# A change to a kernel

A Trainium2 kernel in Tile for eight cores. Each change is traced through the code before it is run; then its result is given, and at the end why.

## The inputs

From the reference program:

~~~python
kernel_name = 'mk_decoder_postln_d1_seqx_r8_cc8c5e'
~~~

The reference program's inputs, by name, type and shape, before any split over the cores:

~~~text
x: bfloat16 [32, 64, 256]
ctx_2048: bfloat16 [32, 64, 256]
L0_attn_w_project: bfloat16 [768, 256]
L0_attn_w_out: bfloat16 [256, 256]
L0_xattn_Wq: bfloat16 [64, 64]
L0_xattn_bq: bfloat16 [64]
L0_xattn_Wk: bfloat16 [64, 64]
L0_xattn_bk: bfloat16 [64]
L0_xattn_Wv: bfloat16 [64, 64]
L0_xattn_bv: bfloat16 [64]
L0_xattn_Wo: bfloat16 [64, 64]
L0_xattn_bo: bfloat16 [64]
L0_ffn_w1: bfloat16 [1024, 256]
L0_ffn_b1: bfloat16 [1024]
L0_ffn_ln_g: bfloat16 [1024]
L0_ffn_ln_b: bfloat16 [1024]
L0_ffn_w2: bfloat16 [256, 1024]
L0_ffn_b2: bfloat16 [256]
~~~

## The kernel

This version passes the check below.

~~~python
import math
import numpy as np
import ml_dtypes
import concourse.bass as bass
import concourse.tile as tile
from concourse import mybir
F32 = mybir.dt.float32
BF = mybir.dt.bfloat16
F16 = mybir.dt.float16
ACT = mybir.ActivationFunctionType
ALU = mybir.AluOpType
AX = mybir.AxisListType
EPS = 1e-5
MAGIC = 1536.0
WMAGIC = 192.0
SH = ("core_a", "core_b", "hbm")
def input_shard_spec():
    return {"x": (SH, None, None), "ctx_2048": (SH, None, None)}
def _consts():
    a = np.zeros((128, 192), np.float32)
    a[:, 0:128] = np.eye(128)
    k = np.arange(128) % 64
    a[:, 128:192] = np.where(k[:, None] > np.arange(64)[None, :], -1e9, 0.0)
    c = np.zeros((128, 512), np.float32)
    kc = 8
    inv = 1.0 / 10000.0 ** (np.arange(0, kc, 2, dtype=np.float32) / kc)
    f = np.arange(256, dtype=np.float32)[:, None] * inv[None, :].astype(np.float32)
    pos = np.concatenate([f, f], axis=-1)
    cos, sin = np.cos(pos).T, np.sin(pos).T
    c[:, 0:256] = np.tile(np.concatenate([cos, sin, cos, sin]), (4, 1))
    c[:, 256:512] = np.tile(np.concatenate([cos, cos, sin, sin]), (4, 1))
    R = np.zeros((8, 8), np.float32)
    for i in range(4):
        R[i, i + 4] = -1.0
        R[i + 4, i] = 1.0
    I8 = np.eye(8, dtype=np.float32)
    e = np.zeros((64, 640), np.float32)
    for h in range(8):
        for blk, (mq, mk) in enumerate([(I8, I8), (R, I8), (I8, R), (R, R)]):
            e[8 * h:8 * h + 8, 32 * h + 8 * blk:32 * h + 8 * blk + 8] = mq.T
            e[8 * h:8 * h + 8, 256 + 32 * h + 8 * blk:256 + 32 * h + 8 * blk + 8] = mk.T
    e[:, 512:576] = np.eye(64)
    e[:, 576:640] = np.eye(64)
    return [v.astype(ml_dtypes.bfloat16) for v in (a, c, e)]
def _constf():
    c = np.zeros((128, 4), np.float32)
    par = (np.arange(128) // 16) % 2
    c[:, 0] = par == 0
    c[:, 1] = par == 1
    c[:, 2] = -0.5
    return c
FLOOR = 1e-5 * math.sqrt(EPS)
def kernel(tc, ins, outs):
    nc = tc.nc
    out = outs[0][:, :, :]
    ins = {k: v[tuple(slice(None) for _ in v.shape)] for k, v in ins.items()}
    V, S, G, PE = nc.vector, nc.scalar, nc.gpsimd, nc.tensor
    ca, cc_, ce = _consts()
    ca_d = nc.inline_tensor(ca, name="kconst_a")
    cc_d = nc.inline_tensor(cc_, name="kconst_c")
    ce_d = nc.inline_tensor(ce, name="kconst_e")
    cf_d = nc.inline_tensor(_constf(), name="kconst_f")
    with tc.sbuf_pool(name="wp", bufs=1) as wp, \
         tc.sbuf_pool(name="work", bufs=2) as wk:
        def sb(name, shape, dt=BF):
            return wp.tile(shape, dt, name=name)
        ring = [0]
        def psS(dt=F32, n=1024, k=None):
            if k is None:
                k = ring[0] % 3
                ring[0] += 1
            return pools[0].tile([128, n], dt, name="psS%d" % k, tag="S%d" % k, bufs=1)
        def psm(shape, dt=F32, tag="M"):
            return pools[0].tile(shape, dt, name="ps" + tag, tag=tag, bufs=1)
        pools = [None]
        xs = sb("xs", [128, 2, 256])
        wpj = sb("wpj", [128, 6, 256])
        wou = sb("wou", [128, 2, 256])
        ca = sb("ca", [128, 192])
        ct = sb("ct", [128, 512])
        ce = sb("ce", [64, 640])
        cf = sb("cf", [128, 4], F32)
        cx = sb("cx", [128, 2, 256])
        wq = sb("wq", [64, 4, 64])
        bi = sb("bi", [64, 4])
        w1 = sb("w1", [128, 8, 256])
        w2 = sb("w2", [128, 2, 1024])
        b1z = sb("b1z", [128, 1024])
        lg = sb("lg", [128, 1024])
        lb = sb("lb", [128, 1024])
        b2 = sb("b2", [128, 256])
        SP = nc.sync
        wpv = ins["L0_attn_w_project"].rearrange("(c p) d -> p c d", p=128)
        SP.dma_start(out=ca[:], in_=ca_d[:, :])
        S.dma_start(out=wpj[:, 0:4], in_=wpv[:, 0:4])
        SP.dma_start(out=xs[:], in_=ins["x"].flatten_outer_dims().rearrange("(p q) d -> q p d", q=128))
        S.dma_start(out=wpj[:, 4:6], in_=wpv[:, 4:6])
        nc.scalar.preload_act_table_set("natural_log_exp_and_others")
        SP.dma_start(out=cf[:], in_=cf_d[:, :])
        SP.dma_start(out=ce[:], in_=ce_d[:, :])
        SP.dma_start(out=wou[:], in_=ins["L0_attn_w_out"].rearrange("(c p) d -> p c d", p=128))
        SP.dma_start(out=cx[:], in_=ins["ctx_2048"].flatten_outer_dims().rearrange("(p q) d -> q p d", q=128))
        SP.dma_start(out=ct[:], in_=cc_d[:, :])
        SP.dma_start(out=w1[:], in_=ins["L0_ffn_w1"].rearrange("(c p) d -> p c d", p=128))
        SP.dma_start(out=w2[:], in_=ins["L0_ffn_w2"].rearrange("(c p) d -> p c d", p=128))
        for i, n in ((1, "Wk"), (0, "Wq"), (2, "Wv"), (3, "Wo")):
            G.dma_start(out=wq[:, i, :], in_=ins["L0_xattn_" + n])
        with nc.allow_non_contiguous_dma(reason="bias columns"):
            for i, n in ((1, "bk"), (0, "bq"), (2, "bv"), (3, "bo")):
                G.dma_start(out=bi[:, i:i + 1], in_=ins["L0_xattn_" + n].unsqueeze(1))
        ident, maskn = ca[:, 0:128], ca[:, 128:192]
        trq, trk = ct[:, 0:256], ct[:, 256:512]
        eqk = [ce[:, 0:256], ce[:, 256:512]]
        dup64 = ce[:, 512:640]
        mh = cf[:, 2:3]
        vab = sb("vab", [128, 2, 2, 16, 17])
        wxT = sb("wxT", [128, 2, 2, 256])
        wbd = sb("wbd", [128, 2, 128])
        dz = [sb("dz%d" % p, [128, 128]) for p in range(2)]
        v9 = [sb("v9_%d" % p, [128, 2, 2, 8, 9]) for p in range(2)]
        onesf = sb("onesf", [128, 128], F32)
        wrm = sb("wrm", [128, 512])
        V.memset(wrm[:], 0.0)
        V.memset(vab[:], 0.0)
        for p in range(2):
            V.memset(vab[0:64, p, 0, :, 16:17], 1.0)
            V.memset(vab[64:128, p, 1, :, 16:17], 1.0)
        V.memset(wxT[:], 0.0)
        V.memset(wbd[:], 0.0)
        for p in range(2):
            G.memset(v9[p][:, :, :, :, 8:9], 1.0)
        G.memset(b1z[:].bitcast(F32), 0.0)
        G.memset(onesf[:], 1.0)
        for p in range(2):
            G.memset(dz[p][:], 0.0)
        SP.dma_start(out=b1z[0:1, :], in_=ins["L0_ffn_b1"].unsqueeze(0))
        SP.dma_start(out=lg[:], in_=ins["L0_ffn_ln_g"].partition_broadcast(128))
        SP.dma_start(out=lb[:], in_=ins["L0_ffn_ln_b"].partition_broadcast(128))
        SP.dma_start(out=b2[:], in_=ins["L0_ffn_b2"].partition_broadcast(128))
        xT = [sb("xT%d" % p, [128, 2, 128]) for p in range(2)]
        wpT = sb("wpT", [128, 2, 768])
        woT = sb("woT", [128, 2, 256])
        qT = [[sb("qT%d%d" % (p, e), [128, 2, 128]) for e in range(2)] for p in range(2)]
        kT = [sb("kT%d" % p, [128, 2, 128]) for p in range(2)]
        PT = [sb("PT%d" % p, [128, 4, 4, 64]) for p in range(2)]
        rc = sb("rc", [128, 96], F32)
        rcs = rc[:, 0:32].rearrange("p (a h o) -> p a h o", a=2, o=1)
        rcx = rc[:, 32:96].rearrange("p (a b t h o) -> p a b t h o", a=2, b=2, t=2, o=1)
        x1 = [sb("x1_%d" % p, [128, 256]) for p in range(2)]
        sts = {}
        def masks(p):
            sts[p] = [psm([128, 256], tag="B%d" % j) for j in range(4)]
            for j in range(4):
                PE.matmul(sts[p][j][:].rearrange("k (a q) -> k a q", a=4), ident,
                          maskn.unsqueeze(1).to_broadcast([128, 4, 64]), start=True, stop=False, skip_group_check=True)
        def trans4(dst, src):
            for dh in range(2):
                for c in range(2):
                    PE.transpose(dst[:, dh, c * 128:(c + 1) * 128], src[:, c, dh * 128:(dh + 1) * 128], ident)
        def x_trans(p, dst):
            for dh in range(2):
                PE.transpose(dst[:, dh, :], xs[:, p, dh * 128:(dh + 1) * 128], ident)
            V.tensor_copy(xT[p][:], dst)
        def proj(p, o_, b0):
            for c in range(2):
                for dh in range(2):
                    PE.matmul(o_[:, c, :], wpT[:, dh, b0 + c * 128:b0 + (c + 1) * 128], xT[p][:, dh, :], start=dh == 0, stop=dh == 1)
        def proj_v(p, o_):
            for dh in range(2):
                PE.matmul(o_, xT[p][:, dh, :], wpT[:, dh, 512:768], start=dh == 0, stop=dh == 1)
            cp = V.tensor_copy if p == 0 else S.copy
            cp(vab[0:64, p, 0, :, 0:16], o_[0:64].rearrange("q (h c) -> q h c", c=16))
            cp(vab[64:128, p, 1, :, 0:16], o_[64:128].rearrange("q (h c) -> q h c", c=16))
        def scores(p):
            for c in range(2):
                for par in range(2):
                    for bb in range(2):
                        for j in range(4):
                            o = (c * 2 + par) * 64
                            PE.matmul(sts[p][j][64 * bb:64 * bb + 64, o:o + 64],
                                      kT[p][32 * j:32 * j + 32, c, 64 * bb:64 * bb + 64],
                                      qT[p][par][32 * j:32 * j + 32, c, 64 * bb:64 * bb + 64],
                                      start=False, stop=True, skip_group_check=True)
            for j in range(4):
                S.activation(PT[p][:, j].rearrange("k a q -> k (a q)"), sts[p][j][:], ACT.Exp, scale=0.25)
        def layernorm(o, s, nm):
            st6 = wk.tile([128, 6], F32, name=nm + "_st")
            mv = wk.tile([128, 2], F32, name=nm + "_mv")
            ve = wk.tile([128, 1], F32, name=nm + "_ve")
            rs = wk.tile([128, 1], F32, name=nm + "_rs")
            V.bn_stats(st6[:], s)
            V.bn_aggr(mv[:], st6[:])
            V.tensor_scalar(ve[:], mv[:, 1:2], EPS, None, ALU.add)
            G.tensor_tensor(rs[:], ve[:], mh, ALU.pow)
            yield
            V.tensor_scalar(o, s, mv[:, 0:1], rs[:], ALU.subtract, ALU.mult)
            return mv, rs
        def self_tail(p, tags="MMM"):
            o = psm([128, 16, 17], tag=tags[0])
            for h in range(16):
                c, j, par = h // 8, (h % 8) // 2, h % 2
                for bb in range(2):
                    PE.matmul(o[64 * bb:64 * bb + 64, h], PT[p][:, j, c * 2 + par, :], vab[:, p, bb, h], start=True, stop=True)
            yield
            att = wk.tile([128, 16, 16], BF, name="att")
            V.reciprocal(rcs[:, p], o[:, :, 16:17])
            V.tensor_tensor(att[:], o[:, :, 0:16], rcs[:, p].to_broadcast([128, 16, 16]), ALU.mult)
            yield
            af = att[:].rearrange("q h c -> q (h c)")
            t = psm([128, 2, 128], BF, tag=tags[1])
            for dh in range(2):
                PE.transpose(t[:, dh, :], af[:, dh * 128:(dh + 1) * 128], ident)
            aT = wk.tile([128, 2, 128], BF, name="aT")
            V.tensor_copy(aT[:], t[:])
            yield
            t = psm([128, 256], tag=tags[2])
            for dh in range(2):
                PE.matmul(t[:], aT[:, dh, :], woT[:, dh, :], start=dh == 0, stop=dh == 1)
            s1 = wk.tile([128, 256], F32, name="s1")
            V.tensor_tensor(s1[:], t[:], xs[:, p, :], ALU.add)
            yield from layernorm(x1[p][:], s1[:], "ln1")
        bx = sb("bx", [128, 5], F32)
        bvd = sb("bvd", [128, 1])
        KS = [[sb("KS%d%d" % (p, g), [128, 2, 256]) for g in range(2)] for p in range(2)]
        QS = [[sb("QS%d%d" % (p, g), [128, 2, 256]) for g in range(2)] for p in range(2)]
        def cross_wx(i, t):
            for half in range(2):
                PE.matmul(t[64 * half:64 * half + 64, :], wq[:, i, :], eqk[i], start=True, stop=True)
            S.copy(wxT[0:64, i, 0, :], t[0:64, :])
            S.copy(wxT[64:128, i, 1, :], t[64:128, :])
        def cross_wbd(t):
            for i in range(2):
                for half in range(2):
                    PE.matmul(t[64 * half:64 * half + 64, i, :], wq[:, 2 + i, :], ident[0:64, 0:64], start=True, stop=True)
            S.copy(wbd[0:64, :, 0:64], t[0:64])
            S.copy(wbd[64:128, :, 64:128], t[64:128])
        def cross_bias(t):
            for i in range(2):
                for g in range(2):
                    PE.matmul(t[:, 2 * i + g:2 * i + g + 1], eqk[i][:, g * 128:(g + 1) * 128], bi[:, i:i + 1], start=True, stop=True)
            PE.matmul(t[:, 4:5], dup64, bi[:, 2:3], start=True, stop=True)
            S.copy(bx[:, 0:4], t[:, 0:4])
            S.copy(bvd[:], t[:, 4:5])
        def cross_bias_o(t):
            PE.matmul(t[:], wbd[:, 1, :], bvd[:], start=True, stop=False)
            PE.matmul(t[:], dup64, bi[:, 3:4], start=False, stop=True)
            V.tensor_copy(bx[:, 4:5], t[:])
        def rope_mm(t, i, g, src):
            for bb in range(2):
                PE.matmul(t[:, bb, :], wxT[:, i, bb, g * 128:(g + 1) * 128], src, start=True, stop=True)
        def ks_stt(p, g, t):
            V.scalar_tensor_tensor(KS[p][g][:], t, bx[:, 2 + g:3 + g], trk.unsqueeze(1).to_broadcast([128, 2, 256]), ALU.add, ALU.mult)
        def ks_evac(p, g, t):
            kb = wk.tile([128, 2, 256], BF, name="kb")
            S.activation(kb[:], t, ACT.Identity, bias=bx[:, 2 + g:3 + g])
            G.tensor_tensor(KS[p][g][:], kb[:], trk.unsqueeze(1).to_broadcast([128, 2, 256]), ALU.mult)
        def qs_evac(p, g, t, bbs=(0, 1)):
            for bb in bbs:
                V.scalar_tensor_tensor(QS[p][g][:, bb, :], t[:, bb, :], bx[:, g:g + 1], trq, ALU.add, ALU.mult)
        def v_mm(p, t):
            for sc in range(2):
                PE.matmul(t[:, sc].rearrange("p b c -> p (b c)"), cx[:, p, sc * 128:(sc + 1) * 128], wbd[:, 0, :], start=True, stop=True)
        def v_evac(p, t):
            V.tensor_copy(v9[p][:, :, :, :, 0:8].rearrange("s k b h c -> s (k b) h c"), t[:].rearrange("s k b (h c) -> s (k b) h c", c=8))
        isq = 1.0 / math.sqrt(8.0)
        on = [sb("on%d" % p, [128, 256]) for p in range(2)]
        ont = [sb("ont%d" % p, [128, 2, 2, 8, 8]) for p in range(2)]
        x2 = [sb("x2_%d" % p, [128, 256]) for p in range(2)]
        accs = {}
        sct, pts = {}, {}
        def unit(u):
            return u // 8, u // 4 % 2, 2 * (u % 2), u // 2 % 2
        def scores_x(u):
            p, bb, j0, g = unit(u)
            sct[u] = psS().rearrange("s (j c t) -> s j c t", j=2, c=2)
            for sc in range(2):
                for jj in range(2):
                    j = 32 * (j0 + jj)
                    PE.matmul(sct[u][:, jj, sc, :], KS[p][g][j:j + 32, bb, sc * 128:(sc + 1) * 128],
                              QS[p][g][j:j + 32, bb, :], start=True, stop=True)
        def exp_x(u):
            pts[u] = wk.tile([128, 2, 2, 256], BF, name="pt", bufs=6)
            S.activation(pts[u][:], sct[u][:], ACT.Exp, scale=isq)
        def pv_heads(p, bb, h, pt):
            for tb in range(2):
                for sc in range(2):
                    PE.matmul(accs[p, bb][:, tb, h, :], pt[:, sc, tb * 128:(tb + 1) * 128], v9[p][:, sc, bb, h, :], start=sc == 0, stop=sc == 1)
        def norm_x(p, bb):
            acc = accs[p, bb]
            V.reciprocal(rcx[:, p, bb], acc[:, :, :, 8:9])
            V.tensor_tensor(ont[p][:, :, bb], acc[:, :, :, 0:8], rcx[:, p, bb].to_broadcast([128, 2, 8, 8]), ALU.mult)
        def pv_x(u):
            p, bb, j0, g = unit(u)
            if u % 4 == 0:
                accs[p, bb] = psm([128, 2, 8, 9], tag="A")
            for jj in range(2):
                pv_heads(p, bb, 4 * g + j0 + jj, pts[u][:, jj])
            if u % 4 == 3:
                norm_x(p, bb)
        lnst = {}
        def cross_tail(p):
            t = psm([128, 256], BF)
            for tb in range(2):
                PE.transpose(t[:, tb * 128:(tb + 1) * 128], ont[p][:, tb].rearrange("t b h c -> t (b h c)"), ident)
            V.tensor_copy(on[p][:], t[:])
            yield
            t = psm([128, 256])
            PE.matmul(t[:], wbd[:, 1, :], on[p][:], start=True, stop=True)
            s2 = wk.tile([128, 256], F32, name="s2")
            V.scalar_tensor_tensor(s2[:], t[:], bx[:, 4:5], x1[p][:], ALU.add, ALU.add)
            lnst[p] = yield from layernorm(x2[p][:], s2[:], "ln2")
        onesb = sb("onesb", [128, 1])
        G.memset(onesb[:], 1.0)
        wa = [sb("wa%d" % i, [128, 2048]) for i in range(2)]
        mw = sb("mw", [128, 2], F32)
        iw = sb("iw", [128, 2], F32)
        w1T = sb("w1T", [128, 2, 1024])
        w2T = sb("w2T", [128, 8, 256])
        identh = sb("identh", [128, 128], F16)
        wfl = [w1[:].rearrange("p c d -> p (c d)"), w2[:].rearrange("p c d -> p (c d)")]
        wz = [sb("wz%d" % i, [128, 2048]) for i in range(2)]
        def w_abs(i, k):
            ks, U16 = slice(k * 1024, (k + 1) * 1024), mybir.dt.uint16
            V.tensor_scalar(wa[i][:, ks].bitcast(U16), wfl[i][:, ks].bitcast(U16), 0x7FFF, None, ALU.bitwise_and)
        def w_scale(i):
            t = psm([128, 1])
            for c in range(16):
                PE.matmul(t[:], wa[i][:, c * 128:(c + 1) * 128], onesb[:], start=c == 0, stop=c == 15)
            wt = wk.tile([128, 1], F32, name="wt")
            V.tensor_copy(wt[:], t[:])
            yield
            t = psm([128, 1])
            PE.matmul(t[:], onesf[:], wt[:], start=True, stop=True)
            V.tensor_scalar(mw[:, i:i + 1], t[:], 1.0 / 262144.0, 1e-5, ALU.mult, ALU.max)
            V.reciprocal(iw[:, i:i + 1], mw[:, i:i + 1])
            w_q1(i, 0)
            w_q1(i, 1)
        wcs = {}
        def w_q1(i, k):
            ks = slice(k * 1024, (k + 1) * 1024)
            wcs[i, k] = wk.tile([128, 1024], BF, name="wc", bufs=2)
            G.tensor_scalar(wcs[i, k][:], wfl[i][:, ks], iw[:, i:i + 1], WMAGIC, ALU.mult, ALU.add)
        def w_q2(i, k):
            ks = slice(k * 1024, (k + 1) * 1024)
            V.tensor_scalar(wz[i][:, ks], wcs[i, k][:], WMAGIC - 1.0, WMAGIC + 1.0, ALU.max, ALU.min)
        def w_trans(i, q, t):
            for c in range(8):
                if i == 0:
                    src = wz[0][:, c * 256 + q * 128:c * 256 + q * 128 + 128]
                else:
                    ic, dd = q * 4 + c // 2, c % 2
                    src = wz[1][:, dd * 1024 + ic * 128:dd * 1024 + ic * 128 + 128]
                PE.transpose(t[:, c * 128:(c + 1) * 128], src, ident)
        def w_evac(i, q, t):
            dst = w1T[:, q, :] if i == 0 else w2T[:, q * 4:(q + 1) * 4, :].rearrange("p c d -> p (c d)")
            V.tensor_scalar(dst, t, WMAGIC, None, ALU.subtract)
        def w1_trans(q):
            t = psm([128, 1024], BF)
            w_trans(0, q, t)
            w_evac(0, q, t[:])
        every = [sb("every0", [128, 8, 258]), sb("every1", [128, 8, 256])]
        mine = [sb("mine0", [128, 258]), sb("mine1", [128, 256])]
        def col(nm):
            return wk.tile([128, 1], F32, name=nm)
        hs = [slice(0, 512), slice(512, 1024)]
        fst = [{}, {}]
        def ffn_quant(p):
            F = fst[p]
            mv, rs = lnst[p]
            ms, rr, am, tq, qs, a, dq, hdq, idq = [col("f%d" % i) for i in range(9)]
            V.tensor_reduce(am[:], x2[p][:], AX.X, ALU.max, apply_absolute_value=True)
            V.tensor_scalar(tq[:], am[:], FLOOR, 1.0 / 127.0, ALU.max, ALU.mult)
            V.reciprocal(qs[:], tq[:])
            xq = wk.tile([128, 256], F16, name="xq")
            V.scalar_tensor_tensor(ms[:], rs[:], mv[:, 1:2], rs[:], ALU.mult, ALU.mult)
            V.tensor_scalar(xq[:], x2[p][:], qs[:], MAGIC, ALU.mult, ALU.add)
            V.tensor_scalar(ms[:], ms[:], EPS, None, ALU.add)
            G.tensor_tensor(rr[:], ms[:], mh, ALU.pow)
            yield
            t = psm([128, 2, 128], F16)
            for dh in range(2):
                PE.transpose(t[:, dh, :], xq[:, dh * 128:(dh + 1) * 128], identh[:])
            xqT = wk.tile([128, 2, 128], BF, name="xqT")
            V.tensor_scalar(xqT[:], t[:], MAGIC, 127.0, ALU.subtract, ALU.min)
            F["xqT"] = xqT
            yield
            V.tensor_scalar(a[:], am[:], rr[:], 1e-5, ALU.mult, ALU.max)
            V.tensor_scalar(dq[:], a[:], mw[:, 0:1], 1.0 / 127.0, ALU.mult, ALU.mult)
            V.reciprocal(idq[:], dq[:])
            V.tensor_scalar(hdq[:], dq[:], 0.5, None, ALU.mult)
            V.tensor_copy(dz[p][:, 0:1], idq[:])
            t = psm([128, 128], BF)
            PE.transpose(t[:], dz[p][:], ident)
            dzT = wk.tile([128, 128], BF, name="dzT")
            yield
            V.tensor_copy(dzT[:], t[:])
            F.update(dzT=dzT, hdq=hdq)
        def ffn_u(p):
            fst[p]["u"] = psS(k=1 + p)
        def warm_on(t, n):
            for _ in range(n):
                PE.matmul(t, wrm[:, 0:128], wrm[:, 0:t.shape[-1]], start=True, stop=True)
        def ffn_mm1a(p):
            F = fst[p]
            for h in hs:
                for dh in range(2):
                    PE.matmul(F["u"][:, h], F["xqT"][:, dh, :], w1T[:, dh, h], start=dh == 0, stop=False)
        def ffn_mm1b(p):
            F = fst[p]
            for h in hs:
                PE.matmul(F["u"][:, h], F["dzT"][:], b1z[:, h], start=False, stop=True)
        def ffn_act(p):
            F = fst[p]
            u, hdq = F["u"], F["hdq"]
            th = wk.tile([128, 1024], F32, name="th")
            sl = wk.tile([128, 1024], F32, name="sl")
            ge = wk.tile([128, 1024], BF, name="ge")
            st = wk.tile([128, 2, 6], F32, name="fst")
            for h in hs:
                S.activation(th[:, h], u[:, h], ACT.Tanh, scale=hdq[:])
            for h in hs:
                yield
                V.scalar_tensor_tensor(sl[:, h], th[:, h], 1.0, u[:, h], ALU.add, ALU.mult)
                S.activation(ge[:, h], sl[:, h], ACT.Gelu, scale=hdq[:])
            for i, h in enumerate(hs):
                yield
                V.bn_stats(st[:, i, :], ge[:, h])
            mv2 = wk.tile([128, 2], F32, name="fmv")
            V.bn_aggr(mv2[:], st[:].rearrange("p a b -> p (a b)"))
            ve, r2, ssq, am2, tq2, qs2, rr2, a2, dq2 = [col("g%d" % i) for i in range(9)]
            V.tensor_scalar(ve[:], mv2[:, 1:2], EPS, None, ALU.add)
            G.tensor_tensor(r2[:], ve[:], mh, ALU.pow)
            x2b = wk.tile([128, 256], BF, name="x2b")
            G.tensor_tensor(x2b[:], x2[p][:], b2[:], ALU.add)
            yield
            z = wk.tile([128, 1024], BF, name="z")
            y = wk.tile([128, 1024], BF, name="y")
            if p == 0:
                nb = col("nb")
                V.tensor_scalar(nb[:], mv2[:, 0:1], r2[:], -1.0, ALU.mult, ALU.mult)
                S.activation(z[:], ge[:], ACT.Identity, scale=r2[:], bias=nb[:])
                yield
                V.tensor_tensor(z[:], z[:], lg[:], ALU.mult)
                V.tensor_tensor(y[:], z[:], lb[:], ALU.add)
            else:
                V.scalar_tensor_tensor(z[:], ge[:], mv2[:, 0:1], lg[:], ALU.subtract, ALU.mult)
                yield
                V.scalar_tensor_tensor(y[:], z[:], r2[:], lb[:], ALU.mult, ALU.add)
            sq = wk.tile([128, 1024], BF, name="sq")
            S.activation(sq[:], y[:], ACT.Square, accum_out=ssq[:])
            yield
            V.tensor_reduce(am2[:], y[:], AX.X, ALU.max, apply_absolute_value=True)
            V.tensor_scalar(tq2[:], am2[:], FLOOR, 1.0 / 127.0, ALU.max, ALU.mult)
            V.reciprocal(qs2[:], tq2[:])
            yq = wk.tile([128, 1024], F16, name="yq")
            yqT = wk.tile([128, 1024], BF, name="yqT")
            o = psm([128, 256], tag="A")
            warm_on(o[:], 10 * p)
            ts = [psS(F16, 512, k=0), psm([128, 512], F16)]
            for i, h in enumerate(hs):
                V.tensor_scalar(yq[:, h], y[:, h], qs2[:], MAGIC, ALU.mult, ALU.add)
                for c in range(4):
                    cc = slice(i * 512 + c * 128, i * 512 + (c + 1) * 128)
                    PE.transpose(ts[i][:, c * 128:(c + 1) * 128], yq[:, cc], identh[:])
            V.tensor_scalar(ssq[:], ssq[:], 1.0 / 1024.0, EPS, ALU.mult, ALU.add)
            G.tensor_tensor(rr2[:], ssq[:], mh, ALU.pow)
            yield
            for i, h in enumerate(hs):
                V.tensor_scalar(yqT[:, h], ts[i][:], MAGIC, 127.0, ALU.subtract, ALU.min)
                for c in range(4 * i, 4 * i + 4):
                    PE.matmul(o[:], yqT[:, c * 128:(c + 1) * 128], w2T[:, c, :], start=c == 0, stop=c == 7)
            V.tensor_scalar(a2[:], am2[:], rr2[:], 1e-5, ALU.mult, ALU.max)
            V.tensor_scalar(dq2[:], a2[:], mw[:, 1:2], 1.0 / 127.0, ALU.mult, ALU.mult)
            yield
            s3 = wk.tile([128, 256], F32, name="s3")
            V.scalar_tensor_tensor(s3[:], o[:], dq2[:], x2b[:], ALU.mult, ALU.add)
            yield from layernorm(mine[p][:, 0:256], s3[:], "ln3")
        def exchange(p):
            with tc.collective(replica_groups=[list(range(8))], shared_outs=[every[p][:]], sems=1) as cc:
                (recv,) = cc.sems
                inc = cc.remote_dma_broadcast_einops(every[p][:], mine[p][:], remote_sem=recv, repeat="R p f -> S p R f")
                cc.wait_inc(recv, inc, acquire=[every[p][:]])
            nc.sync.dma_start(out=out.flatten_outer_dims().rearrange("(r p q) d -> p q r d", r=8, p=2)[p], in_=every[p][:, :, 0:256])
        cnt = sb("cnt", [128, 2], F32)
        okc = sb("okc", [128, 2], F32)
        unsafe = sb("unsafe", [128, 1], mybir.dt.int32)
        def check_ranges():
            cj = wk.tile([128, 96], BF, name="cj")
            V.tensor_scalar(cj[:], rc[:], 1e25, 0.0, ALU.is_le, ALU.add, accum_out=cnt[:, 0:1])
            V.tensor_scalar(cj[:], rc[:], 1e-25, 0.0, ALU.is_ge, ALU.add, accum_out=cnt[:, 1:2])
            V.tensor_reduce(okc[:, 0:1], cnt[:], AX.X, ALU.add)
            V.tensor_scalar(mine[0][:, 256:258], okc[:, 0:1].to_broadcast([128, 2]), 191.5, None, ALU.is_ge)
        def gather_flag():
            V.tensor_reduce(okc[:, 1:2], every[0][:, :, 256], AX.X, ALU.add)
            t = psm([128, 1], tag="S2")
            PE.matmul(t[:], onesf[:], okc[:, 1:2], start=True, stop=True)
            V.tensor_scalar(unsafe[:], t[:], 1023.5, None, ALU.is_lt)
        def recompute():
            nm = sb("nm", [128, 4, 32])
            V.memset(nm[:], 0.0)
            def sel(j, i, n):
                return ident[32 * j:32 * j + 32, 32 * j + i:32 * j + i + 1].to_broadcast([32, n])
            def neg_max_T():
                t = psm([128, 128], BF, "M")
                PE.transpose(t[:], nm[:].rearrange("p j i -> p (j i)"), ident)
                nmT = wk.tile([128, 128], BF, name="nmT")
                V.tensor_copy(nmT[:], t[:])
                return nmT
            for p in range(2):
                for j in range(4):
                    t = psm([128, 4, 64], tag="S%d" % (j % 3))
                    for a_ in range(4):
                        for bb in range(2):
                            o = t[64 * bb:64 * bb + 64, a_, :]
                            PE.matmul(o, maskn, ident[:, 0:64], start=True, stop=False, skip_group_check=True)
                            PE.matmul(o, qT[p][a_ % 2][32 * j:32 * j + 32, a_ // 2, 64 * bb:64 * bb + 64],
                                      kT[p][32 * j:32 * j + 32, a_ // 2, 64 * bb:64 * bb + 64], start=False, stop=True, skip_group_check=True)
                    V.tensor_reduce(nm[:, j, 0:4], t[:], AX.X, ALU.max, negate=True)
                nmT = neg_max_T()
                for j in range(4):
                    t = psm([128, 256], tag="S%d" % (j % 3))
                    PE.matmul(t[:].rearrange("k (a q) -> k a q", a=4), ident,
                              maskn.unsqueeze(1).to_broadcast([128, 4, 64]), start=True, stop=False, skip_group_check=True)
                    for a_ in range(4):
                        for bb in range(2):
                            o = t[64 * bb:64 * bb + 64, 64 * a_:64 * a_ + 64]
                            PE.matmul(o, kT[p][32 * j:32 * j + 32, a_ // 2, 64 * bb:64 * bb + 64],
                                      qT[p][a_ % 2][32 * j:32 * j + 32, a_ // 2, 64 * bb:64 * bb + 64], start=False, stop=False, skip_group_check=True)
                            PE.matmul(o, sel(j, a_, 64), nmT[32 * j:32 * j + 32, 64 * bb:64 * bb + 64], start=False, stop=True, skip_group_check=True)
                    S.activation(PT[p][:, j].rearrange("k a q -> k (a q)"), t[:], ACT.Exp, scale=0.25)
                run(self_tail(p))
                for g in range(2):
                    qa = psm([128, 2, 256])
                    rope_mm(qa, 0, g, x1[p][:])
                    qs_evac(p, g, qa)
                for bb in range(2):
                    for h in range(8):
                        g, j = h // 4, h % 4
                        t = psm([128, 2, 256], tag="S%d" % (h % 3))
                        for c in range(2):
                            PE.matmul(t[:, c, :], QS[p][g][32 * j:32 * j + 32, bb, c * 128:(c + 1) * 128], KS[p][g][32 * j:32 * j + 32, bb, :],
                                      start=True, stop=True)
                        V.tensor_reduce(nm[:, j, 2 * g:2 * g + 2], t[:], AX.X, ALU.max, negate=True)
                    nmT = neg_max_T()
                    accs[p, bb] = psm([128, 2, 8, 9], tag="A")
                    for h in range(8):
                        g, j = h // 4, h % 4
                        t = psm([128, 2, 256], tag="S%d" % (h % 3))
                        for sc in range(2):
                            PE.matmul(t[:, sc, :], KS[p][g][32 * j:32 * j + 32, bb, sc * 128:(sc + 1) * 128],
                                      QS[p][g][32 * j:32 * j + 32, bb, :], start=True, stop=False, skip_group_check=True)
                            for c in range(2):
                                PE.matmul(t[:, sc, c * 128:(c + 1) * 128], sel(j, 2 * g + c, 128), nmT[32 * j:32 * j + 32, :], start=False, stop=True, skip_group_check=True)
                        pt = wk.tile([128, 2, 256], BF, name="ptf")
                        S.activation(pt[:], t[:], ACT.Exp, scale=isq)
                        pv_heads(p, bb, h, pt)
                    norm_x(p, bb)
                run(cross_tail(p))
                run(ffn_quant(p))
                ffn_u(p)
                ffn_mm1a(p)
                ffn_mm1b(p)
                run(ffn_act(p))
            for p in range(2):
                exchange(p)
        def run(gen, n=99):
            for _ in range(n):
                if next(gen, "end") == "end":
                    return
        E = mybir.EngineType
        def warm(n, cols=512, tag="B0"):
            wt_ = psm([128, 512], tag=tag)
            for _ in range(n):
                PE.matmul(wt_[:, 0:cols], wrm[:, 0:128], wrm[:, 0:cols], start=True, stop=True)
        with tc.manual_schedule(engines={E.PE, E.Activation, E.DVE, E.Pool}):
          with tc.psum_pool(name="ps1", bufs=1) as ps1:
            pools[0] = ps1
            T2 = [128, 2, 256]
            warm(5)
            masks(0)
            mt = psm([128, 2, 128], BF, "B4")
            x_trans(0, mt[:])
            tq_ = psm(T2, BF, "B5")
            trans4(tq_, wpj[:, 0:2])
            S.copy(wpT[:, :, 0:256], tq_[:])
            tk_ = psm(T2, BF, "B6")
            trans4(tk_, wpj[:, 2:4])
            V.tensor_copy(wpT[:, :, 256:512], tk_[:])
            q0 = psm([128, 2, 128], tag="B4")
            proj(0, q0, 0)
            S.activation(qT[0][0][:], q0[:], ACT.Copy, scale=cf[:, 0:1])
            tv_ = psm(T2, BF, "B7")
            trans4(tv_, wpj[:, 4:6])
            k0 = psm([128, 2, 128], tag="B5")
            proj(0, k0, 256)
            V.tensor_copy(kT[0][:], k0[:])
            V.tensor_scalar(qT[0][1][:], q0[:], cf[:, 1:2], None, ALU.mult)
            S.copy(wpT[:, :, 512:768], tv_[:])
            xt1 = psm([128, 2, 128], BF, "B6")
            x_trans(1, xt1[:])
            scores(0)
            v0 = psm([128, 256], tag="B7")
            proj_v(0, v0[:])
            q1 = psm([128, 2, 128], tag="B4")
            proj(1, q1, 0)
            k1 = psm([128, 2, 128], tag="B5")
            proj(1, k1, 256)
            V.tensor_scalar(qT[1][1][:], q1[:], cf[:, 1:2], None, ALU.mult)
            to_ = psm(T2, BF, "B6")
            trans4(to_, wou)
            st0 = self_tail(0, ("B7", "B4", "B5"))
            run(st0, 1)
            S.activation(qT[1][0][:], q1[:], ACT.Copy, scale=cf[:, 0:1])
            S.copy(woT[:], to_)
            run(st0, 1)
            V.tensor_copy(kT[1][:], k1[:])
            wx = psm([128, 256], tag="B0")
            cross_wx(1, wx[:])
            wx = psm([128, 256], tag="B1")
            cross_wx(0, wx[:])
            bt = psm([128, 2, 64], tag="B2")
            cross_wbd(bt)
            run(st0, 1)
            cbt = psm([128, 5], tag="B3")
            cross_bias(cbt)
            ks0 = psm(T2, tag="B6")
            rope_mm(ks0, 1, 0, cx[:, 0, :])
            run(st0, 1)
            ks_stt(0, 0, ks0[:])
            ks1 = psm(T2, tag="B7")
            rope_mm(ks1, 1, 1, cx[:, 0, :])
            ks_evac(0, 1, ks1[:])
            masks(1)
            vp0 = psm([128, 2, 2, 64], tag="B4")
            v_mm(0, vp0)
            scores(1)
            ks2 = psm(T2, tag="B5")
            rope_mm(ks2, 1, 0, cx[:, 1, :])
            ks_evac(1, 0, ks2[:])
            ks3 = psm(T2, tag="B7")
            rope_mm(ks3, 1, 1, cx[:, 1, :])
            v1t = psm([128, 256], tag="B0")
            proj_v(1, v1t[:])
            ks_evac(1, 1, ks3[:])
            run(st0)
            v_evac(0, vp0)
            qa = psm(T2, tag="B6")
            rope_mm(qa, 0, 0, x1[0][:])
            qb = psm(T2, tag="B5")
            rope_mm(qb, 0, 1, x1[0][:])
            for bb in range(2):
                qs_evac(0, 0, qa, (bb,))
                qs_evac(0, 1, qb, (bb,))
          with tc.psum_pool(name="ps2", bufs=1, reuse_waits="tile") as ps2:
            pools[0] = ps2
            ring[0] = 0
            st1, ct0, fq0 = self_tail(1), cross_tail(0), ffn_quant(0)
            def rope_q(g):
                t = psm(T2)
                rope_mm(t, 0, g, x1[1][:])
                qs_evac(1, g, t)
            def v_pair1():
                t = psm([128, 2, 2, 64], tag="A")
                v_mm(1, t)
                v_evac(1, t)
            ws0, ws1 = w_scale(0), w_scale(1)
            plan = {
                0: [v_pair1, lambda: run(st1, 1), lambda: w_abs(0, 0)],
                1: [lambda: run(st1, 1), lambda: w_abs(0, 1)],
                2: [lambda: run(st1), lambda: V.tensor_copy(identh[:], ident)],
                3: [lambda: run(ws0, 1)],
                4: [lambda: run(ws0, 1)],
                5: [lambda: rope_q(0)],
                6: [lambda: rope_q(1), lambda: w_abs(1, 0)],
                7: [lambda: cross_bias_o(psm([128, 1])), lambda: w_abs(1, 1)],
                8: [lambda: run(ws1, 1), lambda: w_q2(0, 0)],
                9: [lambda: run(ws1, 1), lambda: w_q2(0, 1)],
                10: [lambda: run(ct0, 1)],
                11: [lambda: run(ct0, 1)],
                12: [lambda: run(ct0), lambda: run(fq0, 1), lambda: w1_trans(0)],
                13: [lambda: w1_trans(1), lambda: w_q2(1, 0)],
                14: [lambda: run(fq0, 2), lambda: w_q2(1, 1)],
                15: [lambda: run(fq0)],
            }
            scores_x(0)
            scores_x(1)
            run(st1, 2)
            for u in range(16):
                if u < 14:
                    scores_x(u + 2)
                exp_x(u)
                if u >= 2:
                    pv_x(u - 2)
                for f in plan.get(u, ()):
                    f()
            nc.scalar.preload_act_table_set("gelu_and_others")
            ffn_u(0)
            ffn_mm1a(0)
            pv_x(14)
            pv_x(15)
            ffn_mm1b(0)
            fa0 = ffn_act(0)
            fa1 = ffn_act(1)
            ct1 = cross_tail(1)
            run(ct1, 2)
            run(fa0, 1)
            run(ct1)
            w2p = psS(BF, 2048, k=0)
            w_trans(1, 0, w2p[:, 0:1024])
            w_trans(1, 1, w2p[:, 1024:2048])
            ffn_u(1)
            warm_on(fst[1]["u"][:, 0:512], 4)
            fq1 = ffn_quant(1)
            run(fq1, 1)
            run(fa0, 1)
            run(fq1, 1)
            w_evac(1, 0, w2p[:, 0:1024])
            ffn_mm1a(1)
            run(fa0, 1)
            run(fq1, 1)
            w_evac(1, 1, w2p[:, 1024:2048])
            run(fq1)
            ffn_mm1b(1)
            run(fa1, 1)
            check_ranges()
            run(fa0, 2)
            run(fa1, 2)
            run(fa0, 1)
            run(fa1, 1)
            run(fa0, 1)
            run(fa1, 1)
            run(fa0, 1)
            run(fa0, 1)
            run(fa1, 1)
            run(fa0, 1)
            run(fa1, 1)
            run(fa0)
            exchange(0)
            run(fa1)
            gather_flag()
            exchange(1)
        rv = nc.values_load(unsafe[0:1, 0:1], min_val=0, max_val=1)
        with tc.If(rv > 0):
            with tc.psum_pool(name="ps3", bufs=1) as ps3:
                pools[0] = ps3
                recompute()
~~~

## The check

Each version is built for the chip and then run in the instruction-level simulator with its race detector on. The run must end, and the outputs must be finite and agree with the reference within bounds. A version can fail by a data race, a semaphore race, a deadlock, NaN or inf, wrong values, a read of memory that it has not written, or a refusal by the build. The simulator fills memory that was never written with NaN and refuses most reads of bytes that still belong to an earlier tile. Tile gives a tile its slot at its first write; tiles of one tag take their slots in the order in which the code first writes them, while other ready work may be reordered; a deadlock over slots is found when the kernel is built.

## Change 1, to the kernel above

~~~diff
--- before.py
+++ after.py
@@ -319,26 +319,25 @@
         identh = sb("identh", [128, 128], F16)
         wfl = [w1[:].rearrange("p c d -> p (c d)"), w2[:].rearrange("p c d -> p (c d)")]
         wz = [sb("wz%d" % i, [128, 2048]) for i in range(2)]
-        def w_abs(i, k):
+        def w_abs(i, k, eng):
             ks, U16 = slice(k * 1024, (k + 1) * 1024), mybir.dt.uint16
-            V.tensor_scalar(wa[i][:, ks].bitcast(U16), wfl[i][:, ks].bitcast(U16), 0x7FFF, None, ALU.bitwise_and)
-        def w_scale(i):
-            t = psm([128, 1])
-            for c in range(16):
-                PE.matmul(t[:], wa[i][:, c * 128:(c + 1) * 128], onesb[:], start=c == 0, stop=c == 15)
-            wt = wk.tile([128, 1], F32, name="wt")
+            eng.tensor_scalar(wa[i][:, ks].bitcast(U16), wfl[i][:, ks].bitcast(U16), 0x7FFF, None, ALU.bitwise_and)
+        def w_scales():
+            t = psm([128, 2])
+            for i in range(2):
+                for c in range(16):
+                    PE.matmul(t[:, i:i + 1], wa[i][:, c * 128:(c + 1) * 128], onesb[:], start=c == 0, stop=c == 15)
+            wt = wk.tile([128, 2], F32, name="wt")
             V.tensor_copy(wt[:], t[:])
             yield
-            t = psm([128, 1])
+            t = psm([128, 2])
             PE.matmul(t[:], onesf[:], wt[:], start=True, stop=True)
-            V.tensor_scalar(mw[:, i:i + 1], t[:], 1.0 / 262144.0, 1e-5, ALU.mult, ALU.max)
-            V.reciprocal(iw[:, i:i + 1], mw[:, i:i + 1])
-            w_q1(i, 0)
-            w_q1(i, 1)
+            V.tensor_scalar(mw[:], t[:], 1.0 / 262144.0, 1e-5, ALU.mult, ALU.max)
+            V.reciprocal(iw[:], mw[:])
         wcs = {}
         def w_q1(i, k):
             ks = slice(k * 1024, (k + 1) * 1024)
-            wcs[i, k] = wk.tile([128, 1024], BF, name="wc", bufs=2)
+            wcs[i, k] = wk.tile([128, 1024], BF, name="wc", bufs=4)
             G.tensor_scalar(wcs[i, k][:], wfl[i][:, ks], iw[:, i:i + 1], WMAGIC, ALU.mult, ALU.add)
         def w_q2(i, k):
             ks = slice(k * 1024, (k + 1) * 1024)
@@ -621,6 +620,8 @@
             bt = psm([128, 2, 64], tag="B2")
             cross_wbd(bt)
             run(st0, 1)
+            w_abs(0, 0, V)
+            w_abs(0, 1, V)
             cbt = psm([128, 5], tag="B3")
             cross_bias(cbt)
             ks0 = psm(T2, tag="B6")
@@ -663,24 +664,25 @@
                 t = psm([128, 2, 2, 64], tag="A")
                 v_mm(1, t)
                 v_evac(1, t)
-            ws0, ws1 = w_scale(0), w_scale(1)
+            wss = w_scales()
+            early = {
+                5: [lambda: rope_q(0)],
+            }
             plan = {
-                0: [v_pair1, lambda: run(st1, 1), lambda: w_abs(0, 0)],
-                1: [lambda: run(st1, 1), lambda: w_abs(0, 1)],
-                2: [lambda: run(st1), lambda: V.tensor_copy(identh[:], ident)],
-                3: [lambda: run(ws0, 1)],
-                4: [lambda: run(ws0, 1)],
-                5: [lambda: rope_q(0)],
-                6: [lambda: rope_q(1), lambda: w_abs(1, 0)],
-                7: [lambda: cross_bias_o(psm([128, 1])), lambda: w_abs(1, 1)],
-                8: [lambda: run(ws1, 1), lambda: w_q2(0, 0)],
-                9: [lambda: run(ws1, 1), lambda: w_q2(0, 1)],
-                10: [lambda: run(ct0, 1)],
-                11: [lambda: run(ct0, 1)],
-                12: [lambda: run(ct0), lambda: run(fq0, 1), lambda: w1_trans(0)],
-                13: [lambda: w1_trans(1), lambda: w_q2(1, 0)],
-                14: [lambda: run(fq0, 2), lambda: w_q2(1, 1)],
-                15: [lambda: run(fq0)],
+                0: [v_pair1, lambda: run(st1, 1), lambda: w_abs(1, 0, V)],
+                1: [lambda: run(st1, 1), lambda: w_abs(1, 1, V)],
+                2: [lambda: run(wss, 1)],
+                3: [lambda: run(st1), lambda: run(wss), lambda: V.tensor_copy(identh[:], ident),
+                    lambda: [w_q1(i, k) for i in range(2) for k in range(2)]],
+                6: [lambda: rope_q(1)],
+                7: [lambda: w_q2(0, 0), lambda: cross_bias_o(psm([128, 1]))],
+                8: [lambda: w_q2(0, 1), lambda: w1_trans(0)],
+                9: [lambda: w1_trans(1)],
+                10: [lambda: w_q2(1, 0)],
+                11: [lambda: run(ct0, 1), lambda: w_q2(1, 1)],
+                12: [lambda: run(ct0, 1)],
+                13: [lambda: run(ct0)],
+                14: [lambda: run(fq0, 1)],
             }
             scores_x(0)
             scores_x(1)
@@ -689,20 +691,25 @@
                 if u < 14:
                     scores_x(u + 2)
                 exp_x(u)
+                for f in early.get(u, ()):
+                    f()
                 if u >= 2:
                     pv_x(u - 2)
                 for f in plan.get(u, ()):
                     f()
             nc.scalar.preload_act_table_set("gelu_and_others")
+            run(fq0, 1)
+            pv_x(14)
+            pv_x(15)
             ffn_u(0)
             ffn_mm1a(0)
-            pv_x(14)
-            pv_x(15)
-            ffn_mm1b(0)
             fa0 = ffn_act(0)
             fa1 = ffn_act(1)
             ct1 = cross_tail(1)
-            run(ct1, 2)
+            run(ct1, 1)
+            run(ct1, 1)
+            run(fq0)
+            ffn_mm1b(0)
             run(fa0, 1)
             run(ct1)
             w2p = psS(BF, 2048, k=0)
~~~

### Trace

1. Hunks in the diff's order.
 - `w_abs` gains `eng`. It writes `wa[i]` halves from `wfl[i]`.
 - `w_scale(i)` becomes `w_scales()`. It uses PSUM tag M twice with shape [128, 2], a [128, 2] `wt`, and writes the whole of `mw` and `iw`. The two `w_q1` calls leave it.
 - Tag `wc` goes from bufs=2 to bufs=4.
 - `w_abs(0, 0, V)` and `w_abs(0, 1, V)` move into the ps1 phase.
 - The plan is redealt, and an `early` table puts `rope_q(0)` ahead of `pv_x(3)`.
 - After the loop, `fq0` is resumed in pieces around `ffn_mm1a(0)`, `pv_x(14)`, `pv_x(15)` and two steps of `ct1`.

2. Do all callers match the new signatures? `w_abs` is called with `V` at four sites: (0,0), (0,1), (1,0), (1,1). `recompute` calls neither `w_abs` nor `w_scale`, and no use of `ws0` or `ws1` is left. The engine is still VectorE, with uint16 in SBUF on both sides and a bitwise op. The Trainium skill says bit-vector mode passes a uint16 stream as raw bits, so 0x7FFF clears the sign. Legal.

3. Early `w_abs(0, *)`: who writes its source? `w1` is filled by `SP.dma_start(out=w1[:], ...)` at the head of the kernel, and `wfl[0]` is a view of that tile, so the dependence is on the same tile. Can VectorE standing on that DMA make a cycle? The SP entries before `w1` load constants and inputs and need no VectorE result of the ps1 phase. `b1z`, which waits for a GpSimd memset, comes after `w2`. VectorE only waits; no cycle.

4. `w_scales`, first part, in one M bank. For i=0, c=0..15 accumulates into column 0, with `start` at c=0 and `stop` at c=15. Then i=1 does the same in column 1. Does the second `start` spoil column 0? By the Trainium skill's PSUM page, a first matmul clears has_written bits over the bank and quadrants, not data. Group 0 has had its 16th matmul before group 1 begins, and nothing adds to column 0 afterwards. Column 0 keeps its sum; the groups are never open together.

5. Second part: `PE.matmul(t[:], onesf[:], wt[:])` gives [128, 2] from fp32 operands 128x128 and 128x2. `mw[:]` and `iw[:]` are [128, 2], so the shapes match. `mw` column i is still the mean of weight i. The inputs: `wa[0]` is written in ps1, `wa[1]` at plan 0 and 1, and `run(wss, 1)` at plan 2 follows all four in the code. `onesb` and `onesf` are memset in setup. The generator has one yield, so `run(wss)` at plan 3 finishes it, and the `w_q1` list comes after it in the same plan entry. `iw` is written before GpSimd reads it.

6. The `wc` slots: plan 3 writes (0,0), (0,1), (1,0), (1,1), four tiles in four slots. The readers are `w_q2(0,0)` at 7, `(0,1)` at 8, `(1,0)` at 10 and `(1,1)` at 11. With two slots the third GpSimd write would have stood on plan 7; with four, none waits for a release. GpSimd's later `pow` of `ct0` comes after these on its queue, and they need only `iw`, so VectorE waiting at plan 7 meets a finite wait. Growth is 2 x 2 KiB per partition, while the listed tiles come to roughly 165 KiB, well away from the limit.

7. Tag M, one buffer, in code order: `st1` o, t, t. The last is read into `s1` at plan 1. Then `wss` t at 2 (copied to `wt` at once), `wss` t at 3 (read by `mw`), `rope_q(0)` at 5, `rope_q(1)` at 6, `cross_bias_o` at 7, `w1_trans` at 8 and 9, and `ct0` at 11 and 12. After the loop, up to `run(fq0)`: `fq0` F16 t, `ct1` t, `ct1` t, `fq0` dz t. Is any tile still owed a read when the next is written? Each of these is read by VectorE inside its own segment, except the o of `st1`, read in segment 2 before segment 3 writes, and the dz t, whose `V.tensor_copy(dzT[:], t[:])` follows a yield. `run(fq0)` runs through that yield with no M tile between. No slot cycle.

8. `st1` has five segments. Two run before the loop, the third at 0, the fourth at 1 (up to the layernorm yield), and the end is now at 3. `x1[1]` is therefore written at 3. `rope_q(0)` at early 5 writes `QS[1][0]`; `scores_x(8)`, unit (1, 0, 0, g=0), is issued in trip 6. `rope_q(1)` at 6 writes `QS[1][1]`; the first g=1 unit is 10, issued in trip 8. Both precede their readers.

9. Quantised weights: `w1_trans(q)` takes `c * 256 + q * 128` for c=0..7, so it takes columns from both halves of `wz[0]` and needs both halves. In trip 8 `w_q2(0, 1)` stands ahead of `w1_trans(0)`, and trip 7 did the first half. `w1T[:, 0]` and `w1T[:, 1]` are complete after trip 9. `wz[1]` is complete at 11; `w_trans(1, ...)` comes after the loop. Sound on both.

10. `ct0` has three segments, at 11, 12 and 13. The first reads `ont[0]`, whose bb=1 half is written by `norm_x(0, 1)` inside `pv_x(7)`, trip 9. The second reads `bx[:, 4:5]`, written by `cross_bias_o` at 7. `lnst[0]` is set at 13, and `fq0` segment 1 at 14 unpacks it. No KeyError, no unwritten read.

11. `fq0` has four segments: seg 1 at 14, and seg 2 after the loop, which sets `F["xqT"]` before `ffn_mm1a(0)`. `identh`, copied at 3, is ready for seg 2. Segs 3 and 4 set `dzT` and `hdq` before `ffn_mm1b(0)` and `run(fa0, 1)`. `ffn_act(0)` is created earlier, but its body starts only at that run, so `F["hdq"]` exists by then.

12. `ffn_u(0)` takes tag S1. Scores use slot u % 3, so S1's last tile is unit 13, read by `exp_x(13)` in trip 13; units 14 and 15 are in S2 and S0. The group opened by `mm1a` in S1 stays open across the `ct1` work, which writes only bank M. Its bits are in other banks, so `mm1b` accumulates. Tag A: `pv_x(12)` to `pv_x(15)` share one tile, and `norm_x(1, 1)` at 15 precedes `ct1`. On ScalarE no Exp follows the gelu preload in this stretch; that order is kept.

13. Weighing: the riskiest new access is `ffn_mm1b(0)` adding to S1 after `ct1` and the rest of `fq0` intervene. It is closed by those using tag M only and by `run(fq0)` standing before it. Second is the pair of groups in one M bank, closed by their sequential order. No fault was met; the forecast is a pass.

Verdict before the run: it passes the check (chance of passing: 90 in 100).

### Result

The version passed the check.

## Why change 1 passed

A near version deadlocked:

~~~text
concourse.bass_interp.DeadlockException: Deadlock detected!
Tile psM_957 (needed by I-958, InstMatmult from kernel.py::308) is waiting for a slot of tag 'M' of pool 'ps2' (bufs=1); all of that tag's slots are held by psM_954.
If the tiles on a line above must be live at the same time, raise bufs= for their tag or give some of them another tag.
Core 0, ins I-960, InstTensorScalarPtr from kernel.py::310 deadlocked waiting for instruction I-958, InstMatmult from kernel.py::308 to complete in instruction I-960
Core 0, ins I-965, InstBNStats from kernel.py::191 deadlocked waiting for instruction I-960, InstTensorScalarPtr from kernel.py::310 to complete in instruction I-965
[cut]
~~~

From that version to this one:

~~~diff
--- before.py
+++ after.py
@@ -708,5 +708,4 @@
             ct1 = cross_tail(1)
             run(ct1, 1)
-            run(fq0, 1)
             run(ct1, 1)
             run(fq0)
~~~

The tightest place is tag M, which has one buffer. `ffn_quant`'s third segment takes an M tile, runs `PE.transpose(t[:], dz[p][:], ident)` and yields. Only the next segment reads the tile, with `V.tensor_copy(dzT[:], t[:])`. If another M tile is first written between these two, it needs the slot while that read stands later on VectorE.

The near version did this. Its extra `run(fq0, 1)` ran the third segment, then `run(ct1, 1)` wrote `cross_tail`'s second tile. The message has psM_957 waiting for tag M held by psM_954, which is likely the dz tile. The `scalar_tensor_tensor` into `s2` (likely I-960) waits for that matmul, I-958, and `bn_stats` (likely I-965) waits for I-960. The copy that frees the slot comes after them on VectorE, whose order `tc.manual_schedule` fixes as written, so the cycle closes.

Here both `ct1` steps come first, and each reads its own M tile before it yields. `run(fq0)` then runs the third and fourth segments together, with no M tile between. In the starting kernel, `run(fq0, 2)` at plan 14 and `run(fq0)` at 15 also had none between.

The rule, from the message and the code: with bufs=1, the read that frees a tile must precede on its engine whatever depends on the next tile.

On a chip. No chip run of this version is shown, and a pass in the simulator leaves that open.

The trace in hindsight. Step 7 decided it: it found the dz tile read across a yield and closed it with "`run(fq0)` runs through that yield with no M tile between". That is the very place where the near version deadlocked. Step 13 ranked the S1 group and the pair of groups in one M bank above it, though the near version's message points to the M slot. The pass settles, for the simulator, the doubts in steps 4, 6 and 12.

To carry over. When generator steps that share a one-buffer PSUM tag are reordered, check each tile whose read lies beyond a yield: no other tile of that tag may be written between the two resumptions if the engine that owes the read must first work on that new tile.
